# A change to a kernel

A Trainium2 kernel in raw Bass. Each change is traced through the code before it is run; then its result is given, and at the end why.

## The inputs

The reference program's inputs, by name, type and shape:

~~~text
x: float32 [2, 512, 128]
cond_256: float32 [2, 32]
L0_cond_rms_w: float32 [128]
L0_cond_wg_W: float32 [128, 8]
L0_cond_wg_b: float32 [8]
L0_cond_gg_W: float32 [32, 8]
L0_cond_gg_b: float32 [8]
L0_cond_W1: float32 [8, 128, 256]
L0_cond_b1: float32 [8, 256]
L0_cond_W2: float32 [8, 256, 256]
L0_cond_b2: float32 [8, 256]
L0_cond_W3: float32 [8, 256, 128]
L0_cond_b3: float32 [8, 128]
L0_ffn_q_w: float32 [128, 128]
L0_ffn_q_b: float32 [128]
L0_ffn_k_w: float32 [128, 64]
L0_ffn_k_b: float32 [64]
L0_ffn_v_w: float32 [128, 64]
L0_ffn_v_b: float32 [64]
L0_ffn_o_w: float32 [128, 128]
L0_ffn_o_b: float32 [128]
L0_ffn_router_w: float32 [128, 8]
L0_ffn_router_b: float32 [8]
L0_ffn_w1: float32 [8, 128, 256]
L0_ffn_b1: float32 [8, 256]
L0_ffn_w2: float32 [8, 256, 128]
L0_ffn_b2: float32 [8, 128]
L1_cond_Wqkv: float32 [384, 128]
L1_cond_bqkv: float32 [384]
L1_cond_Wout: float32 [128, 128]
L1_cond_bout: float32 [128]
L1_cond_Wc1: float32 [128, 160]
L1_cond_bc1: float32 [128]
L1_cond_Wc2: float32 [16, 128]
L1_cond_bc2: float32 [16]
L1_cond_We1: float32 [128, 32]
L1_cond_be1: float32 [128]
L1_cond_We2: float32 [128, 128]
L1_cond_be2: float32 [128]
L1_cond_ln_g: float32 [128]
L1_cond_ln_b: float32 [128]
L1_ffn_router_w: float32 [16, 128]
L1_ffn_router_b: float32 [16]
L1_ffn_w1: float32 [16, 128, 512]
L1_ffn_b1: float32 [16, 512]
L1_ffn_w2: float32 [16, 512, 128]
L1_ffn_b2: float32 [16, 128]
~~~

## The kernel

This version passes the check below. Parts that the changes do not touch are left out, as marked.

~~~python
import concourse.bass as bass
from concourse import mybir
from contextlib import ExitStack
P = 128
B, S, D = 2, 512, 128
TPB = S // P
NT = B * TPB
EA, MA = 8, 256
EB, MB = 8, 256
EC, MC = 16, 512
CAP = 160
WA = 4 * MA + 4
GA = ((1, 4), (4, 8))
NTA = tuple(2 * (b - a) + EA - 1 for a, b in GA)
S0 = EA + 3
S1 = S0 + NTA[0]
NIA = S1 + NTA[1]
RING, YRING = 6, 4
NSLOT = EC * CAP
NST = NSLOT // P
ROW = D + 1
NPAIR = 2 * B * S
H = 16
HPG = 4
NG = H // HPG
SL = 32
VW = 16
HD = (4, 8)
FC = MC // P
CD = 32
FI = 0.3 * 0.7
ON_CHIP = tuple((L, G) for L in range(2) for G in (0, 1, 2, 4))
NSEL = 3
WB = 4 * MB // 2 + 2
# ... lines 35 to 41 stand in the diff
         ("steps", TPB), ("lower", EA * EA), ("tile_at", EC), ("before", P)]
LATE = [("wqk0", P), ("bqk0", 1), ("wv0", H * HD[0]), ("bv0", H * HD[0]), ("wo0", P), ("bo0", 1),
        ("rb_w", EB), ("rb_b", EB), ("b2b", P),
        ("wq1", P), ("wk1", P), ("wv1", P), ("bq1", 1), ("bk1", 1), ("bv1", P),
        ("wc1x", P), ("wc1c", P), ("bc1", 1), ("wc2", H), ("bc2", H),
        ("we1", P), ("be1", 1), ("we2", P), ("be2", P), ("ln_g", P), ("ln_b", P), ("pe", S),
        ("wout", P), ("bout_col", 1), ("bout", P), ("rc_w", EC), ("rc_b", EC),
        ("b1c", EC * FC), ("b2c", EC), ("ones", P), ("minus", 1), ("pair", 2 * NT)]
def places(fields):
    at, out = 0, {}
    for name, n in fields:
        out[name] = (at, at + n)
        at += n
    return out, at
EARLY_AT, EARLY_N = places(EARLY)
LATE_AT, LATE_N = places(LATE)
def build(nc, x_tok_d, xT_d, early_d, late_d, sel_d, wa_d, wb_d, wc_d, out_d):
    F32, F32R, BF16, U32 = mybir.dt.float32, mybir.dt.float32r, mybir.dt.bfloat16, mybir.dt.uint32
    ALU, ACT, AX = mybir.AluOpType, mybir.ActivationFunctionType, mybir.AxisListType
    ctx = ExitStack()
    with ctx:
        def sb(name, shape, dt=F32):
            return ctx.enter_context(nc.sbuf_tensor(name, shape, dt))
        def sem(name):
            return ctx.enter_context(nc.semaphore(name))
        packed_d = nc.dram_tensor("packed_rows", [NSLOT, ROW], F32, kind="Internal").ap()
        x_put_d = [nc.dram_tensor(f"x_pairs{g}", [NTB * P, D], F32, kind="Internal").ap() for g in range(2)]
        x_put_d = [x_put_d[g] for g in (0, 1, 1, 0)]
        y_put_d = [nc.dram_tensor(f"y_pairs{g}", [NTG[g] * P, D], F32, kind="Internal").ap() for g in range(4)]
        pair_d = nc.dram_tensor("result_pairs", [NPAIR, D], F32, kind="Internal").ap()
        parts_d = [[[nc.dram_tensor(f"{kind}_parts{L}{b}", [H, 3, HD[L], S], F32, kind="Internal").ap() for kind in "qk"]
                    for b in range(B)] for L in range(2)]
        REGIONS = (("xT_yT", 2 * B * S), ("wa", EA * WA), ("wb", EB * WB), ("wc_late", EC // 2 * 2 * MC),
                   ("work", 4608))
        with ExitStack() as once:
            f32_at = {name: once.enter_context(nc.sbuf_tensor(name, [P, n], F32)) for name, n in REGIONS}
        f32r_at = {name: sb(name + "_r", [P, n], F32R) for name, n in REGIONS}
        x_tok = sb("x_tok", [P, NT, D])
        xT_yT = f32_at["xT_yT"][:, :].rearrange("p (k s) -> p k s", k=2)
        xT, yT = xT_yT[:, 0, :], xT_yT[:, 1, :]
        mlaT = xT
        early = sb("early", [P, EARLY_N])
        late = sb("late", [P, LATE_N])
        sel0 = sb("sel0", [P, NSEL, 4, P], F32R)
        sel1 = f32r_at["wc_late"][:, 4096:4096 + NSEL * 4 * P].rearrange("p (n w s) -> p n w s", n=NSEL, w=4)
        sel = (sel0[:, :, :, :], sel1)
        wa = f32_at["wa"][:, :].rearrange("p (e n) -> p e n", e=EA)
        wb = f32_at["wb"][:, :].rearrange("p (e n) -> p e n", e=EB)
        wc_late = f32_at["wc_late"][:, :].rearrange("p (e n) -> p e n", e=EC // 2)
        wc = [wa[:, e, 0:2 * MC] if e < EC // 2 else wc_late[:, e - EC // 2, :] for e in range(EC)]
        ident_r = sb("ident_r", [P, P], F32R)
        wgs = sb("wgs", [P, EA])
        gbias = sb("gbias", [P, B, EA])
        ssq = sb("ssq", [P, NT])
        rstd = sb("rstd", [P, NT])
        lg = sb("lg", [P, NT, EC])
        pr = sb("pr", [P, NT, EC])
        rmx = sb("rmx", [P, NT])
        rsm = sb("rsm", [P, NT])
        top8 = sb("top8", [P, NT, 8])
        idx8 = sb("idx8", [P, NT, 8], U32)
        idxf = sb("idxf", [P, NT, 2])
        oh = sb("oh", [P, 2, NT, EC])
        cw = sb("cw", [P, NT, EA])
        c0 = sb("c0", [P, NT, D])
        work = f32_at["work"]
        to_pack = work[:, 0:2 * NT * ROW].rearrange("p (k t c) -> p k t c", k=2, t=NT)
        y = to_pack[:, 0, :, 0:D]
        squares = work[:, 0:NT * D].rearrange("p (t d) -> p t d", d=D)
        cwT = work[0:EA, 4096:4608]
        OT, aoT, tT = work[:, 3072:3584], work[:, 3584:4096], work[:, 4096:4608]
        h1_a = work[:, 1024:1792].rearrange("p (i c s) -> p i c s", i=3, c=2)
        y_a = work[:, 1792:2304].rearrange("p (i d) -> p i d", i=YRING)
        h2_a = work[:, 2304:3072].rearrange("p (i c s) -> p i c s", i=3, c=2)
        xpT = work[:, 3072:4096].rearrange("p (i s) -> p i s", i=8)
        y_dense = yT.rearrange("p (e d) -> p e d", d=D)
        back_a = [work[:, 0:6 * D].rearrange("p (t k d) -> p t k d", k=2, d=D),
                  yT.rearrange("p (t k d) -> p t k d", k=2, d=D)]
        wa_ring = f32_at["wc_late"][:, 0:RING * WA].rearrange("p (r n) -> p r n", r=RING)
        wa_space = f32_at["wa"][:, :]
# ... lines 122 to 134 left out
        NV = B * TPB * H * VW
        v_c = sb("v_c", [P, NV + S])
        vaug = v_c[:, 0:NV].rearrange("p (b t h v) -> p b t h v", b=B, t=TPB, h=H)
        cT = v_c[:, NV:NV + S]
        Kp = sb("Kp", [P, 3, HPG, S], F32R)
        Ks = sb("Ks", [P, 2, S])
        over = cT[:, 0:32].rearrange("p (e t) -> p e t", e=EA)
        tiles_of, first_at = cT[:, 32:40], cT[:, 40:48]
        below = cT[:, 64:128].rearrange("p (e f) -> p e f", e=EA)
        rank = cT[:, 128:160].rearrange("p (t e) -> p t e", t=TPB)
        picked = cT[:, 160:224].rearrange("p (k t e) -> p k t e", k=2, t=TPB)
        ends, expert_f = cT[0:1, 224:232], cT[0:1, 232:248]
        past = cT[0:1, 256:384].rearrange("p (i e) -> p i e", e=EA)
# ... lines 148 to 167 left out
        coh = sb("coh", [P, TPB, H])
# ... lines 169 to 191 left out
        SLOTS = {"p2": (2, 3), "p3": (3, 4), "p4": (4, 5), "p5": (5, 6),
                 "m0": (0, 1), "m1": (1, 2), "s0": (2, 4), "s1": (4, 6), "pv": (6, 7), "mi": (7, 8)}
        full = {s: sem("full_" + s) for s in SLOTS}
        taken = {s: sem("taken_" + s) for s in SLOTS}
        def ps(s):
            a, b = SLOTS[s]
            return PS[:, a, :] if b == a + 1 else PS[:, a:b, :]
        x_in, xT_in, early_in, late_in, sel_in = (sem(n) for n in ("x_in", "xT_in", "early_in", "late_in", "sel_in"))
        sel1_in = sem("sel1_in")
        wa_in = [sem(f"wa_in{e}") for e in range(EA)]
        wb_in = sem("wb_in")
        wc_in = [sem(f"wc_in{q}") for q in range(4)]
        consts_r, consts_b = sem("ident_r_ready"), sem("bf16_consts")
        zero_ready, pool_clear, clear0 = sem("zero_ready"), sem("pool_clear"), sem("cleared")
        ssq_done, var_done, sd_done = sem("ssq_done"), sem("var_done"), sem("sd_done")
        gate_w_ready = sem("gate_w_ready")
        shifted, expd, cw_ready = sem("logits_shifted"), sem("logits_expd"), sem("cw_ready")
        dve_chain = sem("dve_chain")
        oha_ready, put_a_ready, ring_set = sem("oha_ready"), sem("put_a_ready"), sem("ring_set")
        x_put, y_got = ([sem(f"{n}{g}") for g in range(4)] for n in ("x_rows_put", "y_rows_got"))
        xp_in = [[sem(f"xp_in{g}_{q}") for q in range(TPB)] for g in range(4)]
        y_out = [sem(f"y_rows_out{r}") for r in range(YRING)]
        c0_ready, keys_clear, keys_set = sem("c0_ready"), sem("keys_clear"), sem("keys_set")
        x_clear = [sem(f"x_rows_clear{g}") for g in range(2)]
        c1_ready = sem("c1_ready")
        field_rT, field_var, field_sd, field_fp = sem("field_rT"), sem("field_var"), sem("field_sd"), sem("field_fp")
        field_mx, field_exp = sem("field_mx"), sem("field_exp")
        H_done, MP_ready, pv_read = sem("high_parts"), sem("maxima_placed"), sem("exps_used")
        parts_out, Kp_set = sem("parts_out"), sem("Kp_set")
        queries_in, keys_in = [sem(f"queries_in{i}") for i in range(3)], [sem(f"keys_in{i}") for i in range(2)]
        coh_e, x_cond_set = sem("coh_expd"), sem("x_plus_cond")
        ohb_ready = sem("ohb_ready")
        gdiff, gexp = sem("gate_difference"), sem("gate_exp")
        put_ready, back_ready, pack_ready = sem("put_ready"), sem("back_ready"), sem("rows_to_pack")
        ZEROED = 16 * (NST // 4 + NPAIR // P // 4)
        zeroed, putted, pk_in = sem("packed_zeroed"), sem("rows_put"), [sem(f"packed_in{q}") for q in range(NST // 4)]
        eo_out, got_in = sem("results_out"), [sem(f"results_in{c}") for c in range(NT // 2)]
        out_ready, out_done = sem("out_ready"), sem("out_done")
        def ea(name):
            a, b = EARLY_AT[name]
            return early[:, a:b]
        def la(name):
            a, b = LATE_AT[name]
            return late[:, a:b]
        ident = ea("ident")
        filled_at = {}
        def wait_full(eng, key):
            s, n = filled_at[key]
            eng.wait_ge(full[s], n)
            return ps(s)
        def wait_taken(eng, key):
            s, n = filled_at[key]
            eng.wait_ge(taken[s], n)
        NGB = B * NG
        STEPS = NGB * TPB
        def maxima_at(i, place):
            n = 3 if i in (TPB - 1, TPB) else 2
            first = 2 * (i + TPB + 1) + (0 if i < TPB else 1 if i == TPB else 2)
            return [divmod(h, 2) for h in (range(first, first + 1) if place == 0 else range(first + 1, first + n))]
        PARTS_OUT, STACK_IN = 16 * 6, 16 * HPG
        LOADED = [(L, G) for L in range(2) for G in range(NGB) if (L, G) not in ON_CHIP]
        PLACED = sorted(LOADED + [(0, 4), (1, 1), (1, 2), (1, 4)])
        def queries_at(L, G):
            return STACK_IN * sum(1 for at in LOADED[:LOADED.index((L, G)) + 1] if at[1] % 3 == G % 3)
        def jobs(L, i, place):
            G, kt = divmod(i, TPB)
            if place == 0:
                return ({1: [("stackQ", 2)], 4: [("sum_a", 1, 0)], 8: [("stackQ", 4)]},
                        {4: [("sum_b", 1, 0)], 9: [("stackQ", 4)]})[L].get(i, []) + {2: [("turn", G - 1)] * (G > 0),
                                                                  3: [("maxT", G + 1)] * (G + 1 < NGB)}.get(kt, [])
            out = ({4: [("sum_a", 1, 1)], 5: [("cT", 1)], 6: [("qk", 1, 0)], 7: [("stackK", 4)], 9: [("v", 1)]},
                   {1: [("vsum", 0)], 4: [("sum_b", 1, 1)], 5: [("cT", 1)], 6: [("qk", 1, 0)], 7: [("qk", 1, 1)],
                    8: [("stackK", 4)], 10: [("tanh", 1)], 11: [("coh", 1)], 13: [("v", 1)], 14: [("vsum", 1)]})[L].get(i, [])
            mid = NG * TPB
            out += ({mid + 3: [("aoT", 0)], mid + 4: [("proj", 0)], mid + 5: [("mrow", 0), ("logits", 0)],
                     mid + 7: [("count_a", 2)], mid + 9: [("gates_b", 0)], mid + 12: [("weightsT", 0), ("ring", 0), ("ring", 1)],
                     mid + 13: [("bias", 0), ("ring", 2), ("ring", 3)], mid + 14: [("ring", 4), ("ring", 5)]},
                    {mid + 5: [("aoT", 0)], mid + 6: [("proj", 0)], mid + 9: [("y", 0)],
                     STEPS - 6: [("logits", 0)], STEPS - 4: [("count", 0)]})[L].get(i, [])
            return out
# ... lines 272 to 286 stand in the diff
        def item_b(n):
            return n if 0 <= n < NTB else n - GAP_B if NTB + GAP_B <= n < 2 * NTB + GAP_B else None
        a_jobs = {(1, 0): [("count_a", 0)], (3, 2): [("count_a", 1)], (5, 2): [("gates_a",)],
                  (S0 - 2, 1): [("xp", 0, 0)], (S0 + 1, 1): [("xp", 0, 1)], (S0 + 5, 1): [("xp", 0, 2)],
                  (S0 + 9, 1): [("xp", 0, 3)], (S1 - 3, 0): [("xp", 1, 0)], (S1 + 1, 1): [("xp", 1, 1)],
                  (S1 + 5, 1): [("xp", 1, 2)], (S1 + 9, 1): [("xp", 1, 3)],
                  (12, 2): [("weightsT_a", 0)], (13, 2): [("bias_a", 0)], (14, 2): [("weightsT_a", 1)],
                  (15, 2): [("bias_a", 1)], (13, 0): [("field", 0)], (15, 0): [("field", 1)], (17, 0): [("field_sd",)],
                  (18, 0): [("field_fp",)], (20, 0): [("field", 2)], (22, 0): [("field", 3)], (22, 2): [("field_exp",)],
                  (24, 0): [("field_norm",)],
                  **{(16 + k, 2): [("dense_a", 2 * k), ("dense_a", 2 * k + 1)] for k in range(EA // 2)},
                  (34, 0): [("sum_a", 0, None)], (34, 2): [("cT", 0)], (35, 2): [("qk", 0, 0), ("v", 0)],
                  (36, 2): [("stackK", 0), ("stackQ", 0), ("stackK2", 0)],
                  (37, 2): [("max", 0, 0), ("max", 0, 1), ("stackK", 1), ("stackK2", 1)],
                  (38, 2): [("max", 1, 0), ("max", 1, 1), ("stackQ", 1)],
                  (39, 2): [("max", 2, 0), ("max", 2, 1), ("stackK", 2), ("stackK2", 2)],
                  (40, 2): [("max", 3, 0), ("max", 3, 1), ("place", 0), ("max", TPB, 0), ("maxT", 0), ("max", TPB, 1)]}
        WARM_A = {(38, "max"): 1, (39, "max"): 3, (40, "max"): 3, (40, "maxT"): 3}
        A_ONLY = ("count_a", "gates_a", "xp", "weightsT_a", "bias_a", "field", "field_sd", "field_fp", "field_exp",
                  "field_norm", "dense_a", "sum_a")
        def live(n):
            return 0 <= n < EA or S0 <= n < NIA
        def h2_by_vector(n):
            return S0 <= n < NIA - 4
        def item_a(n):
            if n < EA:
                return None, n
            return (0, n - S0) if n < S1 else (1, n - S1)
        def xp_at(g, i):
            return 4 * ((TPB * g + i // 4) % 2) + i % 4
        def weights_of(n):
            return wa[:, n, :] if n < EA else wa_ring[:, (n - S0) % RING, :]
        NQ = NST // 4
        ROWS, EO_ROWS = 4 * P, 2 * P
        c_steps, pks, eos = [], 0, 0
        for e in range(-1, EC):
            while pks * ROWS < min(e + 3, EC) * CAP and (pks * ROWS < (e + 2) * CAP or e >= 0):
                c_steps.append(("pk", pks))
                pks += 1
            if e + 1 < EC:
                c_steps.append(("h1", e + 1))
            while (eos + 1) * EO_ROWS <= e * CAP:
                c_steps.append(("eo", eos))
                eos += 1
            if e >= 0:
                c_steps.append(("out", e))
        c_steps += [("eo", k) for k in range(eos, 2 * NQ)]
        block = ctx.enter_context(nc.Block())
        @block.tensor
        def _(pe):
            fills = {s: 0 for s in SLOTS}
            mm = nc.tensor.matmul
            def claim(key, s):
                if fills[s]:
                    pe.wait_ge(taken[s], fills[s])
                fills[s] += 1
                filled_at[key] = (s, fills[s])
                return ps(s)
            def filled(last, key):
                last.then_inc(full[filled_at[key][0]], 1)
            in_turn = {"on": False, "n": 0}
            def spot(usual):
                if not in_turn["on"]:
                    return usual
                in_turn["n"] += 1
                return ("m0", "m1", "mi")[in_turn["n"] % 3]
            def transposes(key, s, tiles, n=P, k=P):
                p = claim(key, s)
                for i, t in enumerate(tiles):
                    last = nc.tensor.transpose(p[0:n, i * P:i * P + k] if k == P else p[0:n, i * k:(i + 1) * k],
                                               t, ident[0:k, 0:k])
                filled(last, key)
            def warm(n, s):
                for _ in range(n):
                    mm(ps(s), ident_r[:, :], Kp[:, 0, 0, :], start=True, stop=True)
            def keep_warm(n):
                pe.wait_ge(taken["m0"], fills["m0"])
                for _ in range(n):
                    mm(ps("m0"), Qs[:, 0, 0:P], Kp[:, 0, 0, :], start=True, stop=True)
            def field(step):
# ... lines 367 to 383 left out
            def attention(L):
                hd = HD[L]
                src = c0 if L == 0 else x1
                def cT_(b):
                    pe.wait_ge((c0_ready, c1_ready)[L], b + 1)
                    transposes((L, "cT", b), spot("mi"), [src[:, b * TPB + t, :] for t in range(TPB)])
                def qk(b, i):
                    wait_taken(pe, (L, "cT", b))
                    w = la("wqk0") if L == 0 else la(("wq1", "wk1")[i])
                    filled(mm(claim((L, "qk", b, i), spot("mi")), w, cT, start=True, stop=True), (L, "qk", b, i))
                def v(b):
                    wait_taken(pe, (L, "cT", b))
                    p = claim((L, "v", b), spot("mi"))
                    for t in range(TPB):
                        last = mm(p[:, t * P:t * P + H * hd], cT[:, t * P:(t + 1) * P], la("wv0" if L == 0 else "wv1"),
                                  start=True, stop=True)
                    filled(last, (L, "v", b))
                def tanh(b):
                    filled(mm(claim(("tanh", b), spot("mi")), la("wc1x"), cT, start=True, stop=True), ("tanh", b))
                def coh_(b):
                    wait_taken(pe, ("tanh", b))
                    p = claim(("coh", b), spot("mi"))
                    for t in range(TPB):
                        last = mm(p[:, t * H:(t + 1) * H], tT[:, t * P:(t + 1) * P], la("wc2"), start=True, stop=True)
                    filled(last, ("coh", b))
# ... lines 409 to 414 left out
                def stack(G, i):
                    if (G, i) == (0, 0):
                        pe.wait_ge((sel_in, sel1_in)[L], 16)
                    wait_taken(pe, (L, "qk", G // NG, L))
# ... lines 419 to 524 left out
                def job(name, *at):
                    if name in ("stackK", "stackQ"):
                        stack(at[0], ("stackK", "stackQ").index(name))
                    elif name == "max":
                        maxima(*at)
                    elif name not in ("stackK2", "place", "sum_a", "sum_b", "gates_b", "ring"):
                        {"y": y_, "logits": logits, "count": count, "weightsT": lambda b: weightsT("b", b),
                         "bias": lambda b: bias("b", b, la("b2b")), "cT": cT_, "qk": qk, "v": v, "tanh": tanh,
                         "coh": coh_, "vsum": vsum_, "turn": turn, "mrow": mrow, "count_a": count_a, "xp": xp,
                         "maxT": place_maxima, "aoT": aoT_, "proj": proj}[name](*at)
# ... lines 535 to 569 left out
            def a_h1(n):
# ... lines 571 to 574 left out
                else:
                    pe.wait_ge(ring_set, n - S0 + 1)
                    wait_taken(pe, ("xp", g, i // 4))
# ... lines 578 to 605 left out
            def xp(g, q):
                pe.wait_ge(xp_in[g][q], 16)
                transposes(("xp", g, q), "mi" if g < 2 else ("m0", "m1")[q % 2],
# ... lines 609 to 625 left out
            def a_job(name, *at):
                if name in A_ONLY:
                    if name in ("count_a", "xp", "field", "weightsT_a", "bias_a"):
                        {"count_a": count_a, "xp": xp, "field": field, "weightsT_a": lambda b: weightsT("a", b),
# ... lines 630 to 649 left out
            def b_h1(m):
                g, i = 2 + m // NTB, m % NTB
                pe.wait_ge(ring_set, sum(NTA) + m + 1)
                wait_taken(pe, ("xp", g, i // 4))
# ... lines 654 to 670 left out
            xp(2, 0)
# ... lines 672 to 727 left out
        def _(act):
# ... lines 729 to 774 left out
            def xp(g, q):
                p = wait_full(act, ("xp", g, q))
                n, a = min(4 * q + 4, NTG[g]) - 4 * q, xp_at(g, 4 * q)
                to = (xpT if g < 2 else xTb)[:, a:a + n, :].rearrange("p i s -> p (i s)")
                A(to, p[:, 0:n * P], ACT.Copy).then_inc(taken[filled_at["xp", g, q][0]], 1)
            def attention(L):
                def cT_(b):
                    p = wait_full(act, (L, "cT", b))
                    A(cT, p, ACT.Copy).then_inc(taken[filled_at[(L, "cT", b)][0]], 1)
                def qk(b, i):
                    p = wait_full(act, (L, "qk", b, i))
# ... lines 786 to 789 left out
                def tanh(b):
                    p = wait_full(act, ("tanh", b))
                    A(tT, p, ACT.Tanh, bias=bc1c[:, b:b + 1]).then_inc(taken[filled_at[("tanh", b)][0]], 1)
                def coh_(b):
                    wait_taken(act, ("coh", b))
                    A(coh[:, :, :], coh2[:, b, :, :], ACT.Exp, scale=-1.0).then_inc(coh_e, 1)
                def stackK(G, half):
# ... lines 797 to 809 left out
                def stackQ(G):
# ... lines 811 to 839 left out
                def mrow(b):
                    p = wait_full(act, ("mrow", b))
                    if b:
                        act.wait_ge(x_put[2], 16 * 2 * TPB)
# ... lines 844 to 848 left out
                def job(name, *at):
                    if name in ("stackK", "stackK2"):
                        stackK(at[0], int(name == "stackK2"))
                    elif name in ("cT", "qk", "tanh", "coh", "stackQ", "maxT", "aoT", "proj", "mrow", "gates_b", "count", "xp"):
                        {"mrow": mrow, "gates_b": gates_b, "xp": xp, "count": count, "cT": cT_, "qk": qk, "tanh": tanh, "coh": coh_,
                         "stackQ": stackQ, "maxT": shifted_queries, "aoT": aoT_, "proj": proj}[name](*at)
# ... lines 855 to 870 left out
            def a_job(name, *at):
                if name not in A_ONLY:
                    first["job"](name, *at)
                elif name in ("gates_a", "xp", "field", "field_sd", "field_exp"):
                    {"gates_a": gates_a, "xp": xp, "field": field, "field_sd": field_sd_, "field_exp": field_exp_}[name](*at)
# ... lines 876 to 904 left out
            xp(2, 0)
# ... lines 906 to 935 left out
        def _(dve):
# ... lines 937 to 959 left out
            V.tensor_copy(before_b[:, :], ea("before")).then_inc(consts_b, 1)
# ... lines 961 to 1044 left out
            def sum_b(b, part):
# ... lines 1046 to 1144 left out
            def attention(L):
                hd = HD[L]
                def qk(b, i):
                    p = wait_full(dve, (L, "qk", b, i))
# ... lines 1149 to 1151 left out
                    V.scalar_tensor_tensor(lo[:, :], p, bias, hi[:, :], ALU.add, ALU.subtract).then_inc(
                        taken[filled_at[(L, "qk", b, i)][0]], 1)
# ... lines 1154 to 1162 left out
                def coh_(b):
                    p = wait_full(dve, ("coh", b))
                    V.tensor_tensor(coh2[:, b, :, :], p[:, 0:TPB * H].rearrange("p (t h) -> p t h", h=H),
                                    la("bc2").unsqueeze(1).to_broadcast([P, TPB, H]), ALU.add).then_inc(
                        taken[filled_at[("coh", b)][0]], 1)
                def vsum_(b):
# ... lines 1169 to 1172 left out
                    link(V.tensor_scalar(coh[:, :, :], coh[:, :, :], 1e-8 / (1.0 - FI), (1.0 + 1e-8) / (1.0 - FI),
                                         ALU.mult, ALU.add))
                    link(V.reciprocal(coh2[:, b, :, :], coh[:, :, :]))
# ... lines 1176 to 1183 left out
                def place(G):
# ... lines 1185 to 1258 left out
                def job(name, *at):
                    if name == "max":
                        maxima(*at)
                    elif name == "place":
                        place(*at)
                    elif name in ("logits", "count", "weightsT", "bias", "qk", "v", "coh", "vsum", "turn", "y", "sum_a", "sum_b",
                                  "count_a", "gates_b", "ring"):
                        {"sum_b": sum_b, "count_a": places_a, "gates_b": gates_b, "ring": lambda m: ring_b(m, expert_b(m)), "y": y_, "logits": logits, "count": count, "weightsT": lambda b: weightsT("b", b),
                         "bias": lambda b: bias("b", b, x1), "qk": qk, "v": v, "coh": coh_, "vsum": vsum_,
                         "sum_a": sum_a, "turn": norm}[name](*at)
                def main():
                    for i in range(STEPS):
                        G, kt = divmod(i, TPB)
                        if kt == TPB - 2 and 0 < G < NGB - 1:
                            place(G + 1)
# ... lines 1274 to 1279 left out
                        if i == TPB - 2:
                            place(1)
# ... lines 1282 to 1359 left out
        def _(sp):
# ... lines 1361 to 1373 left out
            def rows_in(g):
                sp.wait_ge(x_put[g], 16 * 2 * (GA[g][1] - GA[g][0] if g < 2 else TPB))
# ... lines 1376 to 1388 left out
            def parts(L, b):
                first = HPG * min(G % NG for l, G in LOADED if (l, G // NG) == (L, b))
                if L == 0:
                    sp.wait_ge(H_done, b + 1)
                    wait_taken(sp, (0, "qk", b, 0))
                    n = H * HD[0]
                    sources = [[t[n * i:n * (i + 1), :] for t in (qH, qL)] for i in range(2)]
                else:
                    for i in range(2):
                        sp.wait_ge(H_done, B + 2 * b + i + 1)
                        wait_taken(sp, (1, "qk", b, i))
# ... lines 1400 to 1477 left out
        @block.gpsimd
        def _(pool):
            blank = ao[:, :, :].rearrange("p t d -> p (t d)")
            nc.gpsimd.memset(blank[:, 0:D], 0.0).then_inc(zero_ready, 1)
            nc.gpsimd.memset(blank[:, D:ROW], float(2 * NPAIR)).then_inc(zero_ready, 1)
            nc.gpsimd.memset(blank[:, ROW:], 0.0).then_inc(zero_ready, 1)
            nc.gpsimd.memset(Kp[:, :, :, :].rearrange("p a j s -> p (a j s)").bitcast(F32), 0.0).then_inc(keys_clear, 1)
            nc.gpsimd.memset(Qs[:, :, :].rearrange("p a s -> p (a s)").bitcast(F32), 0.0).then_inc(keys_set, 1)
            nc.gpsimd.memset(Ks[:, :, :].rearrange("p a s -> p (a s)"), 0.0).then_inc(keys_set, 1)
            nc.gpsimd.memset(MP[:, :, :, :].rearrange("p a j s -> p (a j s)").bitcast(F32), 0.0)
            nc.gpsimd.memset(vaug[:, :, :, :, :], 0.0).then_inc(pool_clear, 1)
            pool.wait_ge(pool_clear, 1)
            nc.gpsimd.memset(vaug[:, :, :, :, HD[0]:HD[0] + 1], 1.0).then_inc(clear0, 1)
            pool.wait_ge(x_in, 16)
            for g in range(2):
                pool.wait_ge(x_clear[g], 16)
                pool.wait_ge(put_a_ready, g + 1)
                for t in range(*GA[g]):
                    for k in range(2):
                        pool.indirect_dma_start(out=x_put_d[g],
                                                out_offset=bass.IndirectOffsetOnAxis(ap=put_a[:, k, t:t + 1], axis=0),
                                                in_=x_tok[:, t, :], in_offset=None, bounds_check=NTA[g] * P - 1,
                                                oob_is_err=False).then_inc(x_put[g], 16)
            pool.dma_start(sel0[:, :, :, :].rearrange("p n w s -> p (n w s)"), sel_d[:, 0:NSEL * 4 * P]).then_inc(sel_in, 16)
            pool.wait_ge(keys_set, 2)
            pool.wait_ge(clear0, 1)
            for j in range(HPG):
                nc.gpsimd.memset(Ks[SL * j:SL * j + 2, :, :], -1.0).then_inc(keys_set, 1)
            def place_keys(L, groups):
                for G in groups:
                    n = PLACED.index((L, G))
                    if (L, G) in LOADED:
                        loads = sum(1 for at in LOADED[:LOADED.index((L, G)) + 1] if PLACED.index(at) % 2 == n % 2)
                        pool.wait_ge(keys_in[n % 2], STACK_IN * loads)
                    else:
                        wait_taken(pool, (L, "stack", G, 0))
                    if G >= 3:
                        wait_full(pool, (L, "s", TPB * (G - 3) + TPB - 1, 1))
                    elif L:
                        wait_full(pool, (0, "s", TPB * (NGB - 3 + (G - NGB) % 3) + TPB - 1, 1))
                    for j in range(HPG):
                        rows = slice(SL * j, SL * (j + 1))
                        nc.gpsimd.tensor_copy(Kp[rows, G % 3, j, :], Ks[rows, n % 2, :]).then_inc(Kp_set, 1)
                        pool.wait_ge(Kp_set, HPG * n + j + 1)
            def rows_back(g, t):
                to = back_a[g][:, t - GA[g][0], :, :] if g < 2 else back_b[g - 2][:, t % TPB, :, :]
                for k in range(2):
                    pool.indirect_dma_start(out=to[:, k, :], out_offset=None, in_=y_put_d[g],
                                            in_offset=bass.IndirectOffsetOnAxis(ap=put_a[:, k, t:t + 1], axis=0),
                                            bounds_check=NTG[g] * P - 1, oob_is_err=False).then_inc(y_got[g], 16)
            for g in range(2):
                for r in range(YRING):
                    pool.wait_ge(y_out[r], 16 * len(range(r, sum(NTA[:g + 1]), YRING)))
                if g:
                    pool.wait_ge(c0_ready, 1)
                for t in range(*GA[g]):
                    rows_back(g, t)
            pool.wait_ge(keys_set, 2 + HPG)
            for g in range(2):
                pool.wait_ge(y_got[g], 16 * 2 * (GA[g][1] - GA[g][0]))
            place_keys(0, [3])
            pool.wait_ge(c0_ready, 2)
            nc.gpsimd.tensor_tensor(x1[:, :, :], x_tok[:, :, :], c0[:, :, :], ALU.add).then_inc(x_cond_set, 1)
            pool.dma_start(sel1.rearrange("p n w s -> p (n w s)"), sel_d[:, NSEL * 4 * P:]).then_inc(sel1_in, 16)
            place_keys(0, range(4, NGB))
            def rows_out(b):
                pool.wait_ge(put_a_ready, 2 + b + 1)
                wait_taken(pool, ("mrow", b))
                for q in range(TPB):
                    pool.wait_ge(xp_in[1 - b][q], 16)
                for t in range(TPB):
                    for k in range(2):
                        pool.indirect_dma_start(out=x_put_d[2 + b],
                                                out_offset=bass.IndirectOffsetOnAxis(
                                                    ap=put_a[:, k, b * TPB + t:b * TPB + t + 1], axis=0),
                                                in_=mla_rows[:, t, :], in_offset=None, bounds_check=NTB * P - 1,
                                                oob_is_err=False).then_inc(x_put[2 + b], 16)
            def results_back(b):
                for r in range(YRING):
                    pool.wait_ge(y_out[r], 16 * len(range(r, sum(NTG[:2 + b + 1]), YRING)))
# ... lines 1558 to 1565 stand in the diff
            pool.wait_ge(y_got[3], 16 * 2 * TPB)
            nc.gpsimd.tensor_copy(to_pack[:, :, :, D], la("pair").rearrange("p (k t) -> p k t", k=2)
                                  ).then_inc(pack_ready, 1)
            pool.wait_ge(pack_ready, 1)
            place_keys(1, range(3, NGB))
            for b in range(B):
                T = slice(b * TPB, (b + 1) * TPB)
                wait_taken(pool, ("y", b))
                nc.gpsimd.tensor_copy(to_pack[:, 1, T, 0:D], y[:, T, :]).then_inc(pack_ready, 1)
                pool.wait_ge(put_ready, b + 1)
                pool.wait_ge(pack_ready, b + 2)
                for t in range(b * TPB, (b + 1) * TPB):
                    for k in range(2):
                        pool.indirect_dma_start(out=packed_d,
                                                out_offset=bass.IndirectOffsetOnAxis(ap=put_at[:, k, t:t + 1], axis=0),
                                                in_=to_pack[:, k, t, :], in_offset=None, bounds_check=NSLOT - 1,
                                                oob_is_err=False).then_inc(putted, 16)
            for q in range(2 * NQ):
                pool.wait_ge(back_ready, q // 2 + 1)
                wait_taken(pool, ("eo", q))
                for t in (2 * q, 2 * q + 1):
                    pool.indirect_dma_start(out=pair_d,
                                            out_offset=bass.IndirectOffsetOnAxis(ap=back_at[:, t:t + 1], axis=0),
                                            in_=eo_tok[:, t, :], in_offset=None, bounds_check=NPAIR - 1,
                                            oob_is_err=False).then_inc(eo_out, 16)
def kernel(**inputs):
    import numpy as np
    import concourse.bacc as bacc
    from concourse.bass_utils import run_bass_kernel_spmd
    a = {k: np.asarray(v) for k, v in inputs.items()}
    f4 = np.float32
    def rows(m):
        m = np.asarray(m, f4)
        out = np.zeros((P, m.shape[1]), f4)
        out[:m.shape[0]] = m
        return out
    def rep(v):
        return np.broadcast_to(np.asarray(v, f4).reshape(1, -1), (P, v.size))
    def cols(v):
        return np.asarray(v, f4).reshape(-1, P).T
    x = a["x"].reshape(B * S, D)
    cond = a["cond_256"]
    q_w = a["L0_ffn_q_w"].reshape(D, H, D // H)[:, :, :HD[0]].reshape(D, H * HD[0])
    q_b = a["L0_ffn_q_b"].reshape(H, D // H)[:, :HD[0]].reshape(-1)
    wqkv, bqkv = a["L1_cond_Wqkv"], a["L1_cond_bqkv"]
    wc1 = a["L1_cond_Wc1"]
    s_, e_ = np.arange(S, dtype=f4), np.arange(0, D, 2, dtype=f4)
    inv = f4(10000.0) ** np.repeat(e_ / f4(D), 2)
    early = {
        "wg": a["L0_cond_wg_W"], "rms": cols(a["L0_cond_rms_w"]), "gg": rows(a["L0_cond_gg_W"]),
        "cond_rep": rows(np.repeat(cond.T[:, :, None], P, axis=2).reshape(CD, B * P)),
        "wg_b": rep(a["L0_cond_wg_b"]), "gg_b": rep(a["L0_cond_gg_b"]),
        "steps": rep(P * np.arange(TPB, dtype=f4)), "lower": rep(P * np.tril(np.ones((EA, EA), f4), -1)),
        "tile_at": rep(P * np.arange(EC, dtype=f4)), "before": np.triu(np.ones((P, P), f4), 1),
        "b3a": rows(a["L0_cond_b3"]),
        "cond": rows(cond.T), "iota": rep(np.arange(EC, dtype=f4)), "ident": np.eye(P, dtype=f4),
    }
    minus = np.zeros((P, 1), f4)
    for j in range(HPG):
        minus[SL * j:SL * j + 2] = -1.0
    late = {
        "wqk0": np.concatenate([q_w, a["L0_ffn_k_w"]], 1), "bqk0": cols(np.concatenate([q_b, a["L0_ffn_k_b"]])),
        "wv0": a["L0_ffn_v_w"], "bv0": rep(a["L0_ffn_v_b"]), "wo0": a["L0_ffn_o_w"], "bo0": cols(a["L0_ffn_o_b"]),
        "rb_w": a["L0_ffn_router_w"], "rb_b": rep(a["L0_ffn_router_b"]),
        "b2b": rows(a["L0_ffn_b2"]),
        "wq1": wqkv[0:D].T, "wk1": wqkv[D:2 * D].T, "wv1": wqkv[2 * D:3 * D].T,
        "bq1": cols(bqkv[0:D]), "bk1": cols(bqkv[D:2 * D]), "bv1": rep(bqkv[2 * D:3 * D]),
        "wc1x": wc1[:, :D].T, "wc1c": rows(wc1[:, D:].T), "bc1": cols(a["L1_cond_bc1"]),
        "wc2": a["L1_cond_Wc2"].T, "bc2": rep(a["L1_cond_bc2"]),
        "we1": rows(a["L1_cond_We1"].T), "be1": cols(a["L1_cond_be1"]), "we2": a["L1_cond_We2"].T,
        "be2": rep(a["L1_cond_be2"]), "ln_g": rep(a["L1_cond_ln_g"]), "ln_b": rep(a["L1_cond_ln_b"]),
        "pe": np.sin(s_[:, None] / inv[None, :]).T,
        "wout": a["L1_cond_Wout"].T, "bout_col": cols(a["L1_cond_bout"]), "bout": rep(a["L1_cond_bout"]),
        "rc_w": a["L1_ffn_router_w"].T, "rc_b": rep(a["L1_ffn_router_b"]),
        "b1c": cols(a["L1_ffn_b1"]), "b2c": cols(a["L1_ffn_b2"]),
        "ones": np.ones((P, P), f4), "minus": minus,
        "pair": (2 * (np.arange(NT)[None, None, :] * P + np.arange(P)[:, None, None])
                 + np.arange(2)[None, :, None]).reshape(P, 2 * NT).astype(f4),
    }
    sel = np.zeros((P, 2 * NSEL, 4, P), f4)
    for at, (L, G) in enumerate((L, G) for L in range(2) for G in range(NSEL)):
# ... lines 1647 to 1677 left out
~~~

## The check

Each version is built for the chip and then run in the instruction-level simulator with its race detector on. The run must end, and the outputs must be finite and agree with the reference within bounds. A version can fail by a data race, a semaphore race, a deadlock, NaN or inf, wrong values, a read of memory that it has not written, or a refusal by the build. The simulator fills memory that was never written with NaN and refuses most reads of bytes that still belong to an earlier tile.

## Change 1, to the kernel above

~~~diff
--- before.py
+++ after.py
@@ -35,7 +35,7 @@
 NTB = 2 * TPB + EB - 1
 NTG = NTA + (NTB, NTB)
 RINGB = 6
-GAP_B = 2
+GAP_B = 8
 LOOPS_B = 2 * NTB + GAP_B + 2
 EARLY = [("wg", EA), ("rms", 1), ("gg", EA), ("cond_rep", B * P), ("wg_b", EA), ("gg_b", EA),
          ("b3a", P), ("cond", B), ("iota", EC), ("ident", P),
@@ -272,15 +272,15 @@
         LATE_B = {(1, 0): [("turn", NGB - 1)], (2, 1): [("aoT", B - 1)], (4, 0): [("proj", B - 1)],
                   (5, 0): [("mrow", B - 1), ("logits", B - 1)], (8, 0): [("count_a", 3)], (11, 0): [("gates_b", B - 1)],
                   (12, 0): [("weightsT", B - 1)], (13, 0): [("bias", B - 1)]}
-        XP_B = {(2, 1): [("xp", 2, 1)], (6, 1): [("xp", 2, 2)], (10, 1): [("xp", 2, 3)], (16, 2): [("xp", 3, 0)],
-                (18, 1): [("xp", 3, 1)], (22, 1): [("xp", 3, 2)], (26, 1): [("xp", 3, 3)]}
-        NEXT_B = {(24, 0): [("sum_b", 0, None)], (24, 2): [("cT", 0)], (25, 2): [("qk", 0, 0)], (26, 0): [("qk", 0, 1)],
-                  (27, 0): [("stackK", 0), ("stackK2", 0)], (27, 2): [("stackQ", 0), ("stackK", 1)],
-                  (28, 0): [("stackQ", 1), ("v", 0)], (28, 2): [("max", 0, 0), ("max", 0, 1)],
-                  (29, 0): [("stackK", 2)], (29, 2): [("max", 1, 0), ("max", 1, 1)],
-                  (30, 0): [("stackQ", 2)], (30, 2): [("max", 2, 0), ("max", 2, 1)],
-                  (32, 0): [("max", 3, 0), ("max", 3, 1), ("tanh", 0)], (32, 2): [("place", 0), ("max", TPB, 0), ("coh", 0)],
-                  (33, 2): [("maxT", 0), ("max", TPB, 1)]}
+        XP_B = {(2, 1): [("xp", 2, 1)], (6, 1): [("xp", 2, 2)], (10, 1): [("xp", 2, 3)], (22, 2): [("xp", 3, 0)],
+                (24, 1): [("xp", 3, 1)], (28, 1): [("xp", 3, 2)], (32, 1): [("xp", 3, 3)]}
+        NEXT_B = {(16, 2): [("sum_b", 0, None), ("cT", 0)], (17, 2): [("qk", 0, 0)], (18, 0): [("qk", 0, 1)],
+                  (19, 0): [("stackK", 0), ("stackK2", 0)], (19, 2): [("stackQ", 0), ("stackK", 1)],
+                  (20, 0): [("stackQ", 1), ("v", 0)], (20, 2): [("max", 0, 0), ("max", 0, 1)],
+                  (21, 0): [("stackK", 2)], (21, 2): [("max", 1, 0), ("max", 1, 1)],
+                  (22, 0): [("stackQ", 2)], (24, 2): [("max", 2, 0), ("max", 2, 1)],
+                  (26, 0): [("max", 3, 0), ("max", 3, 1)], (28, 2): [("place", 0), ("max", TPB, 0)],
+                  (30, 2): [("maxT", 0), ("max", TPB, 1)], (38, 0): [("tanh", 0)], (38, 2): [("coh", 0)]}
         def fill_jobs(n, place):
             at = (n, place)
             return [(0, k) for k in LATE_B.get(at, [])] + [(0, k) for k in XP_B.get(at, [])] + [(1, k) for k in NEXT_B.get(at, [])]
@@ -1558,8 +1558,9 @@
                 for t in range(b * TPB, (b + 1) * TPB):
                     rows_back(2 + b, t)
             rows_out(0)
+            results_back(0)
             rows_out(1)
-            results_back(0)
+            pool.wait_ge(x_put[3], 16 * 2 * TPB)
             place_keys(1, [1, 2])
             results_back(1)
             pool.wait_ge(zeroed, ZEROED)
~~~

### Trace

1. The diff, in order.
 - `GAP_B = 2` becomes 8. This reaches `LOOPS_B` and `item_b`.
 - `XP_B`: the four transposes of batch 1's gathered rows, `("xp", 3, q)`, move six loops later. They touch banks `m0`/`m1` and `xp_in[3][q]`.
 - `NEXT_B`: layer 1's start for batch 0 (`sum_b`, `cT`, `qk`, the stacks, `v`, the maxima) moves from loops 24-33 to 16-30. `tanh` and `coh` move to loop 38.
 - Pool: `results_back(0)` goes ahead of `rows_out(1)`, and a wait on `x_put[3]` for 16*2*TPB = 128 is added before `place_keys(1, [1, 2])`.

2. Loop counts. NTB = 2*4 + 8 - 1 = 15. `LOOPS_B` was 30 + 2 + 2 = 34 and is now 40.
 `item_b(n)` gives n for 0..14 and None for 15..22. The test `NTB + GAP_B <= n < 2 * NTB + GAP_B` is 23 <= n < 38, and n - 8 gives 15..29. Items 0, 14, 15 and 29 therefore fall in loops 0, 14, 23 and 37. All thirty appear once, and loops 38 and 39 drain the last ones. The last new job key is (38, 2), inside 40 loops.

3. `XP_B`. Item 15 uses i = 0 and waits on `("xp", 3, 0)`. That transpose is at (22, 2), before loop 23. Quarter 1 serves items 19-22, loops 27-30, and is at (24, 1). Quarter 2 serves items 23-26, loops 31-34, and is at (28, 1). Quarter 3 serves items 27-29, loops 35-37, and is at (32, 1). Each key is claimed before its reader.
 Does a later `xp` overwrite rows still in use? `xp_at(3, i)` is 4*((12 + i//4) % 2) + i % 4, so quarters 0 and 2 share slots 0-3. Quarter 2 at loop 28 follows items 15-18, which end their first stage by loop 26. Quarter 3 at loop 32 follows items 19-22, ending at 30. The lead relative to the items is the old one shifted by six.

4. Pool order. `results_back(0)` waits for `y_out[r]` at 16*len(range(r, 13 + 15 + 15, 4)). With 43 items the values for r = 0..3 are 176, 176, 176 and 160. Those are the outputs of groups 0, 1 and 2 and need nothing from group 3's rows. Then `rows_out(1)` waits for `put_a_ready` 4, `("mrow", 1)` and `xp_in[0][q]`.
 The mover jobs for batch 1 stand at (5, 0), (8, 0) and (11, 0), all before loop 16. The scalar engine's `mrow(1)` waits for `x_put[2]` at 128, which `rows_out(0)` still supplies first. So no printed line of group 2 needs `x_put[3]`.

5. Can the new order close a cycle? `rows_in(3)` on the sync queue waits for `x_put[3]`, now issued after group 2's `y_out` counts. If that queue placed `rows_in(3)` ahead of group 2's last result stores, the two would wait on each other. The sync engine's order is in the lines left out. Printed evidence: no hunk alters that engine, and the former `xp(3, 0)` at (16, 2) stood at item 14's drain loop (14 + 2 = 16), so a store loop that finishes group 2 and then gathers group 3 would have fitted. This stays an exposure and not a finding.

6. `sum_b(0)` at (16, 2). It needs `y_got[2]`, hence all outputs up to item 14. `LOOPS_B` allows two loops after an item, so item 14's last stage is in loop 16. Place 2 is the later place of the loop, and the store can then proceed without further work from the vector queue, provided the evacuation stands ahead of the fill. That line is left out. `cT(0)` then waits for `c1_ready` 1, which `sum_b(0)` supplies; the tensor engine's outputs are already issued by then on the same reading.

7. Do the moved jobs overwrite scratch still in use? `cT` shares columns with `below`, `rank`, `picked`, `expert_f` and `past`, used by counting. Batch 1's counting and gating are at (8, 0) and (11, 0), before (16, 2) in queue order.
 Could the weight ring read `expert_f` later? In the old schedule `cT` came at loop 24, when item 22 was current; with `RINGB = 6`, the ring refills for items 28 and 29 were still to come. A refill reading those columns would already have met overwritten data, so ring refills do not rely on them after that point.

8. `tanh` at (38, 0) still reads `cT` of batch 0. The next `cT` write is job `("cT", 1)` at i = 5 of the layer 1 main loop, after all B loops. `coh` at (38, 2) follows it and waits for `("tanh", 0)`; `vsum(0)` is at i = 1 of that main loop. `tT`, columns 4096:4608 of `work`, is now written later than before, after `aoT(1)` and `proj(1)` at loops 2 and 4. The order closes.

9. Stacks and keys. `stackK(0)` at (19, 0) follows `qk` at (17, 2) and (18, 0). `stack` waits for `sel1_in`, whose load precedes `place_keys(0, range(4, NGB))` on Pool. In `PLACED`, (0,3)..(0,7) take 0-4, and (1,1), (1,2) take 5 and 6: opposite halves of `Ks`. `place_keys` waits for the stacks at (19, 2) and (21, 0). The first use of group 1's keys is `("max", TPB, 0)` at (28, 2), after `place` for group 0. Pool needs only `x_put[3]` before, and those scatters wait for nothing in loops 16-28.

10. The added wait. `x_put[3]` receives 8 scatters of 16, so 128 is its final value, all from `rows_out(1)` just above. It is reachable and exact. It holds `place_keys` and `results_back(1)` until the rows of `mla_rows` have been read. The Trainium skill's DMA page says that only the full increment means the transfer has landed, and this waits for the full sum.

11. Other shared memory. `results_back(0)` reads `y_put_d[2]` and writes `back_b[0]`, while `rows_out(1)` writes `x_put_d[3]`; the DRAM tensors are distinct. Before the change the gather could already overlap the unwaited scatter, so swapping the two removes no completion wait between them. `keep_warm` reads `Kp[:, 0, 0, :]` and `Qs`; its call sites are left out, so an overlap with the earlier `stackK(0)` cannot be shown.

12. Weighing. Counts, leads and key order hold. The riskiest new dependence is group 3's scatters behind group 2's `y_out` counts, closed on the printed side by step 4 and open only in the sync queue's order. A hang there is the leading alternative; a race on `Kp` in the longer gap comes second. The forecast is a pass.

Verdict before the run: it passes the check (chance of passing: 62 in 100).

### Result

The version passed the check. It also gave the right result on a Trainium2 chip.

## Why change 1 passed

A near version failed with a data race:

~~~text
RaceCondition: Serialization hazard (Pool instruction with Q7 core 2 reading SBUF partitions 32-47 then Pool instruction with Q7 core 0 reading SBUF partitions 32-47): the earlier instruction completes at semaphore $158 >= 128 and engine Pool has only waited for $158 >= 0 when the current instruction issues; two Q7 cores both reading, or both writing, the same 16 SBUF partitions at the same time can corrupt data and hang the Pool engine (seen on trn2 hardware). Make the Pool engine wait for the earlier instruction's completion before it issues the current one.
Earlier instruction:
[cut]
~~~

From that version to this one:

~~~diff
--- before.py
+++ after.py
@@ -1561,4 +1561,5 @@
             results_back(0)
             rows_out(1)
+            pool.wait_ge(x_put[3], 16 * 2 * TPB)
             place_keys(1, [1, 2])
             results_back(1)
~~~

The risky place is Pool's step from `rows_out(1)` to `place_keys(1, [1, 2])`. Each scatter covers all partitions from 0, so its core 2 serves partitions 32-47. `place_keys` copies `Ks[rows, n % 2, :]` with `rows` starting at 32 when j = 1, so there core 0 serves 32-47. The message states the rule: two Q7 cores must not read the same 16 partitions at once. The Trainium skill's GPSIMD page adds that consecutive Pool instructions do not hold the cores together.

`pool.wait_ge(x_put[3], 16 * 2 * TPB)` orders them. Four tiles times two scatters times 16 give 128, so it passes only after all eight. The near version lacks exactly this line, and its message reports a completion at 128 of which Pool had waited for 0. The pair is likely the last scatter and the j = 1 copy.

In the kernel before the change an indirect chain likely protected them. `rows_in(3)` waits for `x_put[3]`, `xp(3, 0)` stood at (16, 2), and `wait_taken(pool, (L, "stack", G, 0))` followed a stack at (27, 2). Now that stack, at (19, 2), precedes `xp(3, 0)` at (22, 2), so the chain no longer covers the scatters. The gathers of `results_back(0)` are likely still covered through `sum_b`, `cT`, `qk` and the stack.

The trace in hindsight. The forecast was right, but its reasons miss the real risk: no step names the Q7 core overlap. Step 10 counts 128 correctly and sees that the line holds `place_keys`, but ties this only to reading `mla_rows`. Step 11 compares the DRAM tensors and passes over the lost chain through `xp(3, 0)`.

Step 9 is false in "Pool needs only `x_put[3]` before": `results_back(0)` now stands first and waits for `y_out` at 176, 176, 176 and 160, and `rows_out(1)` has its own waits. The rest of that sentence, that the scatters "wait for nothing in loops 16-28", conflicts with step 6: the scatters now stand behind the stores of item 14, whose last stage step 6 puts in loop 16.

Steps 5, 6 and 7 and the `keep_warm` doubt in step 11 rested on left-out lines. The pass settles for the simulator that the sync order does not hang and that the early `cT` write and `Kp` fill are not reported as races. The chip gave the right result.

To carry over. When jobs move earlier, check which Pool completions were covered only through a chain of other engines. Before a Pool compute instruction starting at a nonzero partition, look for a wait on earlier Pool DMAs that touch those partitions from other cores.
